# A change to a kernel

A Trainium2 kernel in raw Bass. Each change is traced through the code before it is run; then its result is given, and at the end why.

## The inputs

From the reference program:

~~~python
kernel_name = 'mk_adj_preln_d1_adj_r2_5d5061'
_drawn_inputs = setup_inputs
def setup_inputs(seed: int=0):
    np.random.seed(seed)
    _w = jnp.asarray
    def _rec_inputs():
        import jax
        import jax.numpy as jnp
        _gk = jax.random.key(seed)
        x = -0.0005207 + 1.001 * jax.random.normal(jax.random.fold_in(_gk, 1), (8, 1024, 128), jnp.float32)
        _a = jax.random.bernoulli(jax.random.fold_in(_gk, 2), 0.00195312, (8, 1024, 1024))
        _a = jnp.logical_or(_a, jnp.swapaxes(_a, -1, -2))
        _a = jnp.logical_or(_a, jnp.eye(1024, dtype=bool))
        adj = _a.astype(jnp.int32)
        return (x, adj)
    x, adj = _rec_inputs()
    def _L0_gnn_setup():
        import jax, jax.numpy as jnp
        import numpy as np
        B, N, IN_F, OUT_F, H, NUM_EDGE_TYPES = (16, 256, 128, 128, 8, 50)
        HEAD_DIM = OUT_F // H
        LN_EPS = 1e-05
        key = jax.random.key(seed)
        ks = jax.random.split(key, 8)
        x = jax.random.normal(ks[0], (B, N, IN_F), dtype=jnp.float32)
        adj = jax.random.randint(ks[1], (B, N, N), 0, 2, dtype=jnp.int32)
        edge_types = jax.random.randint(ks[2], (B, N, N), 0, NUM_EDGE_TYPES, dtype=jnp.int32)
        W = jax.random.normal(ks[3], (IN_F, OUT_F), dtype=jnp.float32) / np.sqrt(IN_F)
        a1 = jax.random.normal(ks[4], (HEAD_DIM,), dtype=jnp.float32) / np.sqrt(HEAD_DIM)
        a2 = jax.random.normal(ks[5], (HEAD_DIM,), dtype=jnp.float32) / np.sqrt(HEAD_DIM)
        edge_emb = jax.random.normal(ks[6], (NUM_EDGE_TYPES, H), dtype=jnp.float32) * 0.02
        edge_emb = edge_emb.at[0].set(0.0)
        ln_gamma = jnp.ones((OUT_F,), dtype=jnp.float32)
        ln_beta = jnp.zeros((OUT_F,), dtype=jnp.float32)
        return {'x': x, 'adj': adj, 'edge_types': edge_types, 'W': W, 'a1': a1, 'a2': a2, 'edge_emb': edge_emb, 'ln_gamma': ln_gamma, 'ln_beta': ln_beta}
    _L0_gnn_all = _L0_gnn_setup()
    _L0_gnn_in = {k: v for k, v in _L0_gnn_all.items() if k in ('W', 'a1', 'a2', 'edge_emb', 'ln_gamma', 'ln_beta')}
    del _L0_gnn_all
    return {'x': x, 'adj': adj, 'L0_gnn_W': _L0_gnn_in['W'], 'L0_gnn_a1': _L0_gnn_in['a1'], 'L0_gnn_a2': _L0_gnn_in['a2'], 'L0_gnn_edge_emb': _L0_gnn_in['edge_emb'], 'L0_gnn_ln_gamma': _L0_gnn_in['ln_gamma'], 'L0_gnn_ln_beta': _L0_gnn_in['ln_beta']}
def setup_inputs(seed=0):
    import zlib
    import numpy as np
    out = dict(_drawn_inputs(seed))
    spreads = {'L0_gnn_ln_gamma': (1.0, 0.2), 'L0_gnn_ln_beta': (0.0, 0.1)}
    factors = {'L0_gnn_edge_emb': 32.15}
    for name, (base, spread) in spreads.items():
        noise = np.random.default_rng([zlib.crc32(name.encode()), seed]).standard_normal(out[name].shape)
        drawn = base * np.exp(spread * noise) if base else spread * noise
        out[name] = jnp.asarray(drawn.astype(out[name].dtype))
    for name, factor in factors.items():
        out[name] = (out[name] * factor).astype(out[name].dtype)
    return out
~~~

## The kernel

This version passes the check below. Lines that stand in the diff are not repeated here, as marked.

~~~python
import numpy as np
import concourse.bass as bass
from concourse import mybir
from contextlib import ExitStack
F32 = mybir.dt.float32
BF16 = mybir.dt.bfloat16
FP8 = mybir.dt.float8e4
U32 = mybir.dt.uint32
U8 = mybir.dt.uint8
ALU = mybir.AluOpType
ACT = mybir.ActivationFunctionType
AX = mybir.AxisListType
def gat_block(nc, x, adj, W, a1, a2, edge_emb, gamma, beta, out):
    Bn, N, F = x.shape
    H = edge_emb.shape[1]
    DH = F // H
    P = 128
    T = N // P
    R = 4
    K = T // R
    V = DH + 1
    C = 2 * V
    PARTS = 3
    CP = PARTS * C
    PITCH = 128
    BANK = 512
    NG = 4
    SLOPE = 0.2
    EPS = 1e-5
    BIG = float(2 ** 60)
    RHO_CAP = 100.0
    DVE_UNITS = [2, 1, 1, 1, 1, 1, 1, 2]
    DVE_G = sum(DVE_UNITS)
    ACT_G = H * T - DVE_G
    s1_rows = nc.dram_tensor("s1_rows", (2, H, N), F32, kind="Internal").ap()
    ctx = ExitStack()
    with ctx:
        def sb(name, shape, dt):
            return ctx.enter_context(nc.sbuf_tensor(name, shape, dt))
        def pb(name, shape, dt):
            return ctx.enter_context(nc.psum_tensor(name, shape, dt))
# ... lines 42 to 48 stand in the diff
        w_s = sb("w_s", [P, 2 * H], F32)
        edge = sb("edge", [P, H], F32)
        gam = sb("gam", [P, F], F32)
        bet = sb("bet", [P, F], F32)
        x_ln = sb("x_ln", [P, T, F], F32)
# ... lines 54 to 67 stand in the diff
        sT = sb("sT", [H, N], F32)
        smax = sb("smax", [2 * H, 1], F32)
        smax_diag = sb("smax_diag", [2 * H, H], F32)
        m_bc = sb("m_bc", [P, H], F32)
        expo = sb("expo", [P, 3, T, H], F32)
# ... lines 73 to 80 stand in the diff
        sumg = [sb(f"sumg{p}", [P, T, H, C], F32) for p in range(2)]
        summ = [sb(f"summ{p}", [P, T, H * V], F32) for p in range(2)]
        lone = sb("lone", [P, T], F32)
        num = sb("num", [P, T * H, V], F32)
        rden = sb("rden", [P, T * H], F32)
# ... lines 86 to 100 stand in the diff
        x_res_ld = sem("x_res_ld")
        adj_ld = sem("adj_ld")
        s1_st = sem("s1_st")
        s1bc_ld = [sem(f"s1bc_ld{q}") for q in range(H // 2)]
        out_st = sem("out_st")
        ident_zero = sem("ident_zero")
        consts = sem("consts")
        waits_met = sem("waits_met")
        ws_prod = sem("ws_prod")
# ... lines 110 to 118 stand in the diff
        hrep_done = sem("hrep_done")
        s_ps = sem("s_ps")
        sT_ps = sem("sT_ps")
        s_kept = sem("s_kept")
        thr_done = sem("thr_done")
        wsum_done = sem("wsum_done")
        sT_done = sem("sT_done")
        smax_done = sem("smax_done")
        diag_done = sem("diag_done")
        m_ps = sem("m_ps")
        m_done = sem("m_done")
# ... lines 130 to 139 stand in the diff
        gen_act = sem("gen_act")
        gen_dve = sem("gen_dve")
        g_done = sem("g_done")
        acc_done = sem("acc_done")
        sumg_done = sem("sumg_done")
        mterm_ps = sem("mterm_ps")
        summ_done = sem("summ_done")
        p_sub = sem("p_sub")
        p_lone = sem("p_lone")
        p_rho = sem("p_rho")
        p_add = sem("p_add")
        p_fix = sem("p_fix")
        p_rden = sem("p_rden")
# ... lines 153 to 162 stand in the diff
        p_y = sem("p_y")
        p_out = sem("p_out")
        def nodes(ap2d):
            return ap2d.rearrange("(k p r) f -> p k r f", k=K, p=P)
        def tiles(t):
            return t.rearrange("p (k r) f -> p k r f", k=K)
        def graph(ap, b):
            return ap[b, :, :] if isinstance(b, int) else ap[bass.ds(b, 1), :, :].rearrange("a n f -> (a n) f")
# ... lines 171 to 176 stand in the diff
                batch(i * 2 + 1, 1, True, True)
                batch(i * 2 + 2, 0, True, True)
            batch(Bn - 1, 1, False, True)
        @block.sync
        def _(sp):
            sp.dma_start(x_ln[:, :, :].rearrange("p (k r) f -> p k r f", k=K), nodes(x[0, :, :])).then_inc(x_ln_ld, 16)
            sp.dma_start(w_sb[:, :], W).then_inc(const_ld, 16)
            for c, v in enumerate((a1, a2)):
                sp.dma_start(a12[:, c, :], v.rearrange("(a d) -> a d", a=1).broadcast_to([P, DH])).then_inc(const_ld, 16)
            sp.dma_start(edge[:, :], edge_emb[1:2, :].broadcast_to([P, H])).then_inc(const_ld, 16)
            for t_, v in ((gam, gamma), (bet, beta)):
                sp.dma_start(t_[:, :], v.rearrange("(a d) -> a d", a=1).broadcast_to([P, F])).then_inc(const_ld, 16)
            def scores_out(n, p):
                sp.wait_ge(sT_done, n + 1)
# ... lines 191 to 197 stand in the diff
                        settle(sp)
                    sp.dma_start(s1bc[:, 2 * q:2 * q + 2, :],
                                 s1_rows[p:p + 1, 2 * q:2 * q + 2, :].broadcast_to([P, 2, N])).then_inc(s1bc_ld[q], 16)
            def load_x_ln(n):
                sp.wait_ge(ln_done, n)
# ... lines 203 to 212 stand in the diff
                if front:
                    load_x_ln(b + 1)
                if post:
                    store_out(b - 1)
                load_x_res(b)
                if front:
                    scores_out(b + 1, 1 - p)
            each_batch(sp, batch)
            store_out(Bn - 1)
            sp.wait_ge(out_st, Bn * 16)
        @block.gpsimd
# ... lines 224 to 229 stand in the diff
            for w in wsum:
# ... lines 231 to 279 stand in the diff
                last.then_inc(wh_ps, 1)
# ... lines 281 to 314 stand in the diff
                    head(b, p, h)
# ... lines 316 to 329 stand in the diff
            def gen(b, p, h):
# ... lines 331 to 347 stand in the diff
            def h_rep(n):
                act.wait_ge(hT_done, n + 1)
# ... lines 350 to 421 stand in the diff
                dve.wait_ge(s1bc_ld[h // 2], (b + 1) * 16)
                if not (first and h < NG):
                    dve.wait_ge(acc_done, n - NG + 1)
                settle(dve)
                for j in range(DVE_UNITS[h]):
                    v.tensor_scalar(g8[:, h % NG, j // R, :, j % R], s1bc[:, h, :], thr[p][:, j, h:h + 1], None,
                                    ALU.is_gt, saturate=False).then_inc(gen_dve, 1)
            def mask_g(b, p, h):
                dve.wait_ge(gen_act, b * ACT_G + sum(T - u for u in DVE_UNITS[:h + 1]))
                dve.wait_ge(gen_dve, b * DVE_G + sum(DVE_UNITS[:h + 1]))
                v.tensor_tensor(g[:, h % NG, :, :], g[:, h % NG, :, :], mask[p][:, :, :], ALU.bitwise_and).then_inc(g_done, 1)
            def sum_parts(b, p, h):
                dve.wait_ge(acc_done, b * H + h + 1)
                v.tensor_reduce(sumg[p][:, :, h, :], acc[h % 2][:, :, 0:CP].rearrange("p t (a c) -> p t c a", a=PARTS),
                                axis=AX.X, op=ALU.add).then_inc(sumg_done, 1)
            def sum_mterm(b, p, q):
                dve.wait_ge(mterm_ps, b * (T // 2) + q + 1)
                v.tensor_reduce(summ[p][:, 2 * q:2 * q + 2, :],
                                mps[:, :, 0:PARTS * H * V].rearrange("p t (a c) -> p t c a", a=PARTS),
# ... lines 441 to 447 stand in the diff
                for t in range(T):
                    v.bn_stats(stats[:, t, :], x_ln[:, t, :]).then_inc(ln_stats, 1)
                dve.wait_ge(ln_stats, (n + 1) * T)
# ... lines 451 to 477 stand in the diff
                dve.wait_ge(smax_done, n + 1)
# ... lines 479 to 513 stand in the diff
                sg = sumg[p][:, :, :, :].rearrange("p t h c -> p (t h) c")
                sm = summ[p][:, :, :].rearrange("p t (h c) -> p (t h) c", c=V)
                r = rho[p][:, :, :].rearrange("p t (h a) -> p (t h) a", a=1).broadcast_to([P, T * H, V])
                v.tensor_scalar(lone[:, :], summ[p][:, :, DH], 0.0, None, ALU.is_equal).then_inc(p_lone, 1)
                v.tensor_tensor(num[:, :, :], sg[:, :, 0:V], r, ALU.mult).then_inc(p_rho, 1)
                dve.wait_ge(p_lone, n + 1)
                v.tensor_tensor(sm, sm, sg[:, :, V:C], ALU.subtract).then_inc(p_sub, 1)
                dve.wait_ge(p_rho, n + 1)
                dve.wait_ge(p_sub, n + 1)
                v.tensor_tensor(num[:, :, :], num[:, :, :], sm, ALU.add).then_inc(p_add, 1)
                dve.wait_ge(p_add, n + 1)
                nt = num[:, :, :].rearrange("p (t h) c -> p t (h c)", t=T)
                for t in range(T):
                    v.scalar_tensor_tensor(nt[:, t, :], wsum[p][:, :, :].rearrange("p h c -> p (h c)"), lone[:, t:t + 1],
                                           nt[:, t, :], ALU.mult, ALU.add).then_inc(p_fix, 1)
                dve.wait_ge(p_fix, (n + 1) * T)
                v.reciprocal(rden[:, :], num[:, :, DH]).then_inc(p_rden, 1)
                dve.wait_ge(p_rden, n + 1)
                v.tensor_tensor(agg[:, :, :].rearrange("p t (h c) -> p (t h) c", c=DH), num[:, :, 0:DH],
                                rden[:, :].rearrange("p (q a) -> p q a", a=1).broadcast_to([P, T * H, DH]),
                                ALU.mult).then_inc(p_agg, 1)
            def out_stats(n):
                dve.wait_ge(p_agg, n + 1)
                for t in range(T):
                    v.bn_stats(stats2[:, t, :], agg[:, t, :]).then_inc(p_stats, 1)
                dve.wait_ge(p_stats, (n + 1) * T)
# ... lines 540 to 568 stand in the diff
                                w_sb[:, :].rearrange("p (h d) -> p h d", h=H),
                                a12[:, c:c + 1, :].broadcast_to([P, H, DH]), ALU.mult).then_inc(ws_prod, 1)
            dve.wait_ge(ws_prod, 2)
            v.tensor_reduce(w_s[:, :], wa_prod[:, :, :].rearrange("p c (h d) -> p (c h) d", h=H), axis=AX.X,
                            op=ALU.add).then_inc(ws_done, 1)
# ... lines 574 to 591 stand in the diff
                    if h:
# ... lines 593 to 600 stand in the diff
                            out_stats(b - 1)
                        if h == 1:
                            out_norm(b - 1)
# ... lines 604 to 622 stand in the diff
            combine(Bn - 1, 1)
            out_stats(Bn - 1)
            out_norm(Bn - 1)
            out_elu(Bn - 1)
_INS = ['x', 'adj', 'L0_gnn_W', 'L0_gnn_a1', 'L0_gnn_a2', 'L0_gnn_edge_emb', 'L0_gnn_ln_gamma', 'L0_gnn_ln_beta']
def kernel(**inputs):
    import concourse.bacc as _bacc
    from concourse.bass_utils import run_bass_kernel_spmd as _run
    nc = _bacc.Bacc("TRN2", target_bir_lowering=False, num_devices=1)
    arrays, args = {}, []
    for name in _INS:
        a = np.ascontiguousarray(inputs[name])
        arrays[f"in_{name}_dram"] = a
        args.append(nc.dram_tensor(f"in_{name}_dram", a.shape, mybir.dt.from_np(a.dtype), kind="ExternalInput").ap())
    o = nc.dram_tensor("out_0_dram", inputs['x'].shape, F32, kind="ExternalOutput").ap()
    gat_block(nc, *args, o)
    r = _run(nc, [arrays], core_ids=[0])
    return r.results[0]["out_0_dram"]
~~~

## The check

Each version is built for the chip and then run in the instruction-level simulator with its race detector on. The run must end, and the outputs must be finite and agree with the reference within bounds. A version can fail by a data race, a semaphore race, a deadlock, NaN or inf, wrong values, a read of memory that it has not written, or a refusal by the build. The simulator fills memory that was never written with NaN and refuses most reads of bytes that still belong to an earlier tile. The race detector takes semaphore waits and drains, with what follows from them, as order. Queue order serves between TensorE's matmuls and transposes, except in the row-tile case below; on another engine it does not order a compute instruction's write after an earlier compute instruction's read, whatever the distance. It also counts as data races, when nothing orders them, two engines on one PSUM bank and 32-partition quadrant, reads included; two matmuls from different row tiles of one tiling mode into one bank and quadrant; and two Pool instructions in which different Q7 cores both read or both write the same 16 partitions, the cores being counted from each operand's start partition. A wait on an engine's compute instruction covers its earlier compute instructions. Most reads of SBUF or PSUM bytes last written under another tensor's name are refused, padding included.

## Change 1, to the kernel above

~~~diff
--- before.py
+++ after.py
@@ -42,7 +42,8 @@
         def sem(name):
             return ctx.enter_context(nc.semaphore(name))
         ident = sb("ident", [P, P], F32)
-        ones = sb("ones", [16, P], F32)
+        ones = sb("ones", [2 * H, P], F32)
+        minus_half = sb("minus_half", [P, T], F32)
         w_sb = sb("w_sb", [P, F], F32)
         a12 = sb("a12", [P, 2, DH], F32)
         wa_prod = sb("wa_prod", [P, 2, F], F32)
@@ -54,14 +55,13 @@
         x_res = sb("x_res", [P, T, F], F32)
         stats = sb("stats", [P, T, 6], F32)
         mv = sb("mv", [P, T, 2], F32)
+        var = sb("var", [P, T], F32)
         rs = sb("rs", [P, T], F32)
-        rs_t = sb("rs_t", [P, T], F32)
         xn = sb("xn", [P, T, F], F32)
         hT = sb("hT", [P, N], F32)
         hsum = sb("hsum", [P, 1], F32)
         hsum_rep = sb("hsum_rep", [P, P], F32)
-        s1n = sb("s1n", [P, T, H], F32)
-        s2n = sb("s2n", [P, T, H], F32)
+        sn = sb("sn", [P, T, 2 * H], F32)
         thr = [sb(f"thr{p}", [P, T, H], F32) for p in range(2)]
         bigs2 = [sb(f"bigs2{p}", [P, T, H], F32) for p in range(2)]
         wsum = [sb(f"wsum{p}", [P, H, V], F32) for p in range(2)]
@@ -73,8 +73,7 @@
         bd = sb("bd", [P, 2, T, H], F32)
         rho = [sb(f"rho{p}", [P, T, H], F32) for p in range(2)]
         s1bc = sb("s1bc", [P, H, N], F32)
-        xf = sb("xf", [P, T * H, C], F32)
-        xp = [sb(f"xp{p}", [P, T, H, PARTS, C], BF16) for p in range(2)]
+        xp = [sb(f"xp{p}", [P, T, H, PARTS, C], F32) for p in range(2)]
         adj8 = sb("adj8", [P, T, N], U8)
         mask = [sb(f"mask{p}", [P, K, N], U32) for p in range(2)]
         g = sb("g", [P, NG, K, N], U32)
@@ -86,15 +85,17 @@
         agg = sb("agg", [P, T, F], F32)
         stats2 = sb("stats2", [P, T, 6], F32)
         mv2 = sb("mv2", [P, T, 2], F32)
+        var2 = sb("var2", [P, T], F32)
         rs2 = sb("rs2", [P, T], F32)
-        rs2_t = sb("rs2_t", [P, T], F32)
         e_out = sb("e_out", [P, T, F], F32)
-        y = sb("y", [P, T, F], F32)
         acc = [pb(f"acc{q}", [P, T, PITCH], F32) for q in range(2)]
         mps = pb("mps", [P, 2, BANK], F32)
         fps = pb("fps", [P, 2 * BANK], F32)
+        mps_flat = mps[:, :, :].rearrange("p a c -> p (a c)")
         g8 = g[:, :, :, :].bitcast(FP8).rearrange("p n k (i r) -> p n k i r", r=R)
         mask8 = [m[:, :, :].bitcast(FP8).rearrange("p k (i r) -> p k i r", r=R) for m in mask]
+        xp16 = [q[:, :, :, :, :].bitcast(BF16).rearrange("p t h a (c w) -> p t h a c w", w=2)[:, :, :, :, :, 1]
+                for q in xp]
         adj_w = adj8[:, :, :].bitcast(F32)
         const_ld = sem("const_ld")
         x_ln_ld = sem("x_ln_ld")
@@ -110,9 +111,8 @@
         ws_done = sem("ws_done")
         ln_stats = sem("ln_stats")
         ln_mv = sem("ln_mv")
-        ln_ln = sem("ln_ln")
-        ln_rs0 = sem("ln_rs0")
-        ln_newton = sem("ln_newton")
+        ln_var = sem("ln_var")
+        ln_rs = sem("ln_rs")
         ln_done = sem("ln_done")
         hT_ps = sem("hT_ps")
         hT_done = sem("hT_done")
@@ -130,10 +130,8 @@
         expo_step = sem("expo_step")
         exp_done = sem("exp_done")
         wh_ps = sem("wh_ps")
-        xf_done = sem("xf_done")
-        hi_done = sem("hi_done")
+        values_done = sem("values_done")
         rest1 = sem("rest1")
-        mid_done = sem("mid_done")
         xp_done = sem("xp_done")
         mask_ps = sem("mask_ps")
         mask_done = sem("mask_done")
@@ -153,10 +151,8 @@
         p_agg = sem("p_agg")
         p_stats = sem("p_stats")
         p_mv = sem("p_mv")
-        p_ln = sem("p_ln")
-        p_rs0 = sem("p_rs0")
-        p_newton = sem("p_newton")
-        p_norm = sem("p_norm")
+        p_var = sem("p_var")
+        p_rs = sem("p_rs")
         p_gam = sem("p_gam")
         p_z = sem("p_z")
         p_exp = sem("p_exp")
@@ -171,6 +167,8 @@
         block = ctx.enter_context(nc.Block())
         def settle(eng):
             eng.sem_inc(waits_met, 1)
+        def is_zero(n):
+            return isinstance(n, int) and n == 0
         def each_batch(eng, batch):
             batch(0, 0, True, False)
             with eng.Fori(0, Bn // 2 - 1) as i:
@@ -191,7 +189,7 @@
                 sp.dma_start(s1_rows[p, :, :], sT[:, :]).then_inc(s1_st, 16)
                 sp.wait_ge(s1_st, (n + 1) * 16)
                 for q in range(H // 2):
-                    if not (isinstance(n, int) and n == 0):
+                    if not is_zero(n):
                         sp.wait_ge(gen_act, (n - 1) * ACT_G + ACT_G - sum(T - u for u in DVE_UNITS[2 * q + 2:]))
                         settle(sp)
                         sp.wait_ge(gen_dve, (n - 1) * DVE_G + sum(DVE_UNITS[:2 * q + 2]))
@@ -203,10 +201,10 @@
                 sp.dma_start(tiles(x_ln[:, :, :]), nodes(graph(x, n))).then_inc(x_ln_ld, 16)
             def store_out(n):
                 sp.wait_ge(p_out, n + 1)
-                sp.dma_start(nodes(graph(out, n)), tiles(y[:, :, :])).then_inc(out_st, 16)
+                sp.dma_start(nodes(graph(out, n)), tiles(x_res[:, :, :])).then_inc(out_st, 16)
             def load_x_res(n):
-                if not (isinstance(n, int) and n == 0):
-                    sp.wait_ge(p_y, n)
+                if not is_zero(n):
+                    sp.wait_ge(out_st, n * 16)
                 sp.dma_start(tiles(x_res[:, :, :]), nodes(graph(x, n))).then_inc(x_res_ld, 16)
             scores_out(0, 0)
             def batch(b, p, front, post):
@@ -224,6 +222,7 @@
         def _(pool):
             pool.memset(ident[:, :], 0.0).then_inc(ident_zero, 1)
             pool.memset(ones[:, :], 1.0).then_inc(consts, 1)
+            pool.memset(minus_half[:, :], -0.5).then_inc(consts, 1)
             pool.wait_ge(ident_zero, 1)
             pool.affine_select(out=ident[:, :], in_=ident[:, :], compare_op=ALU.not_equal, fill=1.0, base=0,
                                pattern=[[-1, P]], channel_multiplier=1).then_inc(consts, 1)
@@ -231,49 +230,61 @@
                 pool.memset(w[:, :, DH:V], float(N)).then_inc(consts, 1)
             def load_adj(n):
                 pool.dma_start(tiles(adj8[:, :, :]), nodes(graph(adj, n))).then_inc(adj_ld, 16)
+            def inverse_roots(n, var_done, var_, rs_, done):
+                pool.wait_ge(var_done, n + 1)
+                pool.tensor_tensor(rs_[:, :], var_[:, :], minus_half[:, :], ALU.pow).then_inc(done, 1)
             load_adj(0)
-            pool.wait_ge(mask_ps, K)
-            load_adj(1)
-            with pool.Fori(2, Bn) as n:
-                pool.wait_ge(mask_ps, n * K)
-                load_adj(n)
+            inverse_roots(0, ln_var, var, rs, ln_rs)
+            def batch(b, p, front, post):
+                if front:
+                    pool.wait_ge(mask_ps, (b + 1) * K)
+                    load_adj(b + 1)
+                if post:
+                    inverse_roots(b - 1, p_var, var2, rs2, p_rs)
+                if front:
+                    inverse_roots(b + 1, ln_var, var, rs, ln_rs)
+            each_batch(pool, batch)
+            inverse_roots(Bn - 1, p_var, var2, rs2, p_rs)
         @block.tensor
         def _(pe):
-            pe.wait_ge(consts, 4)
+            pe.wait_ge(consts, 5)
             def mask_transpose(n, k):
-                if k == 0:
+                if k:
+                    pe.wait_ge(mask_done, n * K + k)
+                else:
                     pe.wait_ge(adj_ld, (n + 1) * 16)
-                    if not (isinstance(n, int) and n == 0):
-                        pe.wait_ge(xf_done, n)
-                else:
-                    pe.wait_ge(mask_done, n * K + k)
-                for t in range(T):
-                    last = nc.tensor.transpose(fps[:, t * P:(t + 1) * P], adj_w[:, t, k * P:(k + 1) * P], ident[:, :])
+                    if not is_zero(n):
+                        pe.wait_ge(summ_done, n * (T // 2))
+                for t in range(T):
+                    last = nc.tensor.transpose(mps_flat[:, t * P:(t + 1) * P], adj_w[:, t, k * P:(k + 1) * P], ident[:, :])
                 last.then_inc(mask_ps, 1)
             def h_transpose(n):
                 pe.wait_ge(ln_done, n + 1)
-                pe.wait_ge(mask_done, (n + 1) * K)
+                if not is_zero(n):
+                    pe.wait_ge(values_done, n * 4)
                 for t in range(T):
                     last = nc.tensor.transpose(fps[:, t * P:(t + 1) * P], xn[:, t, :], ident[:, :])
                 last.then_inc(hT_ps, 1)
             def scores(n):
                 pe.wait_ge(hT_done, n + 1)
-                if isinstance(n, int) and n == 0:
-                    pe.wait_ge(ws_done, 1)
-                else:
-                    pe.wait_ge(summ_done, n * (T // 2))
-                for t in range(T):
-                    nc.tensor.matmul(mps[:, 0, t * 2 * H:(t + 1) * 2 * H], hT[:, t * P:(t + 1) * P], w_s[:, :],
+                if is_zero(n):
+                    pe.wait_ge(ws_done, 2)
+                for t in range(T):
+                    nc.tensor.matmul(fps[:, t * 2 * H:(t + 1) * 2 * H], hT[:, t * P:(t + 1) * P], w_s[:, :],
                                      start=True, stop=True)
                 pe.wait_ge(hrep_done, n + 1)
-                nc.tensor.matmul(mps[:, 0, P:2 * P], hsum_rep[:, :], w_sb[:, :], start=True, stop=True).then_inc(s_ps, 1)
-                for c in range(2):
-                    last = nc.tensor.matmul(fps[0:2 * H, c * BANK:(c + 1) * BANK], w_s[:, :],
-                                            hT[:, c * BANK:(c + 1) * BANK], start=True, stop=True)
+                nc.tensor.matmul(fps[:, P:2 * P], hsum_rep[:, :], w_sb[:, :], start=True, stop=True).then_inc(s_ps, 1)
+            def scores_by_row(n):
+                pe.wait_ge(s_kept, (n + 1) * 2)
+                pe.wait_ge(wsum_done, n + 1)
+                for t in range(T):
+                    last = nc.tensor.transpose(fps[0:2 * H, t * P:(t + 1) * P], sn[:, t, :], ident[:, :])
                 last.then_inc(sT_ps, 1)
-            def max_and_values(n):
+            def largest(n):
                 pe.wait_ge(diag_done, n + 1)
-                nc.tensor.matmul(mps[:, 1, 0:H], ones[:, :], smax_diag[:, :], start=True, stop=True).then_inc(m_ps, 1)
+                nc.tensor.matmul(fps[:, 0:H], ones[:, :], smax_diag[:, :], start=True, stop=True).then_inc(m_ps, 1)
+            def node_values(n):
+                pe.wait_ge(m_done, n + 1)
                 for t in range(T):
                     last = nc.tensor.matmul(fps[:, t * F:(t + 1) * F], hT[:, t * P:(t + 1) * P], w_sb[:, :],
                                             start=True, stop=True)
@@ -281,34 +292,37 @@
             def head(b, p, h):
                 n = b * H + h
                 pe.wait_ge(g_done, n + 1)
-                if h >= 2 or not (isinstance(b, int) and b == 0):
+                if h >= 2 or not is_zero(b):
                     pe.wait_ge(sumg_done, n - 1)
                 settle(pe)
                 for t in range(T):
                     for j in range(T):
-                        last = nc.tensor.matmul(acc[h % 2][:, t, 0:CP], g8[:, h % NG, j // R, t * P:(t + 1) * P, j % R],
-                                                xp[p][:, j, h, :, :].rearrange("p a c -> p (a c)"),
+                        last = nc.tensor.matmul(acc[h % 2][:, t, 0:CP].rearrange("p (a c) -> p a c", a=PARTS),
+                                                g8[:, h % NG, j // R, t * P:(t + 1) * P, j % R],
+                                                xp16[p][:, j, h, :, :],
                                                 start=(j == 0), stop=(j == T - 1))
                 last.then_inc(acc_done, 1)
             def mterm(b, p, q):
                 if q:
                     pe.wait_ge(summ_done, b * (T // 2) + q)
                 else:
-                    pe.wait_ge(m_done, b + 1)
+                    pe.wait_ge(mask_done, (b + 1) * K)
                 settle(pe)
                 for c in range(2):
                     t = 2 * q + c
                     for j in range(T):
                         last = nc.tensor.matmul(mps[:, c, 0:PARTS * H * V],
                                                 mask8[p][:, j // R, t * P:(t + 1) * P, j % R],
-                                                xp[p][:, j, :, :, V:C].rearrange("p h a c -> p a h c"),
+                                                xp16[p][:, j, :, :, V:C].rearrange("p h a c -> p a h c"),
                                                 start=(j == 0), stop=(j == T - 1))
                 last.then_inc(mterm_ps, 1)
+            h_transpose(0)
+            scores(0)
+            scores_by_row(0)
+            largest(0)
+            node_values(0)
             for k in range(K):
                 mask_transpose(0, k)
-            h_transpose(0)
-            scores(0)
-            max_and_values(0)
             def batch(b, p, front, post):
                 pe.wait_ge(xp_done, b + 1)
                 for h in range(H):
@@ -316,14 +330,18 @@
                     if h < T // 2:
                         mterm(b, p, h)
                     if front:
-                        if h < K:
-                            mask_transpose(b + 1, h)
+                        if h == 1:
+                            h_transpose(b + 1)
+                        elif h == 2:
+                            scores(b + 1)
                         elif h == 3:
-                            h_transpose(b + 1)
+                            scores_by_row(b + 1)
                         elif h == 4:
-                            scores(b + 1)
+                            largest(b + 1)
+                            mask_transpose(b + 1, 0)
                         elif h == 5:
-                            max_and_values(b + 1)
+                            node_values(b + 1)
+                            mask_transpose(b + 1, 1)
             each_batch(pe, batch)
         @block.scalar
         def _(act):
@@ -331,17 +349,14 @@
                 n = b * H + h
                 first = isinstance(b, int) and b == 0
                 act.wait_ge(s1bc_ld[h // 2], (b + 1) * 16)
+                if h == 0:
+                    act.wait_ge(thr_done, (b + 1) * 2)
                 if not (first and h < NG):
                     act.wait_ge(acc_done, n - NG + 1)
                 settle(act)
                 for j in range(DVE_UNITS[h], T):
                     nc.scalar.activation(g8[:, h % NG, j // R, :, j % R], s1bc[:, h, :], ACT.Relu,
                                          bias=bigs2[p][:, j, h:h + 1], scale=BIG, saturate=False).then_inc(gen_act, 1)
-            def ln_log(n):
-                act.wait_ge(ln_mv, (n + 1) * (T + 1))
-                nc.scalar.activation(rs_t[:, :], rs[:, :], ACT.Ln).then_inc(ln_ln, 1)
-                act.wait_ge(ln_ln, n + 1)
-                nc.scalar.activation(rs_t[:, :], rs_t[:, :], ACT.Exp, scale=-0.5).then_inc(ln_rs0, 1)
             def h_out(n):
                 act.wait_ge(hT_ps, n + 1)
                 nc.scalar.activation(hT[:, :], fps[:, :], ACT.Relu, accum_out=hsum[:, :]).then_inc(hT_done, 1)
@@ -350,72 +365,42 @@
                 nc.scalar.activation(hsum_rep[:, :], hsum[:, :].broadcast_to([P, P]), ACT.Copy).then_inc(hrep_done, 1)
             def rows_out(n):
                 act.wait_ge(sT_ps, n + 1)
-                if not (isinstance(n, int) and n == 0):
+                if not is_zero(n):
                     act.wait_ge(s1_st, n * 16)
                 nc.scalar.activation(sT[:, :], fps[0:H, :], ACT.Copy).then_inc(sT_done, 1)
             def exps(n, p):
                 act.wait_ge(expo_step, (n + 1) * 4)
                 nc.scalar.activation(bd[:, :, :, :], expo[:, 0:2, :, :], ACT.Exp).then_inc(exp_done, 1)
                 nc.scalar.activation(rho[p][:, :, :], expo[:, 2, :, :], ACT.Exp).then_inc(exp_done, 1)
-            def part(n, p, which, after, done):
-                act.wait_ge(after, n + 1 if which else (n + 1) * 4)
-                nc.scalar.activation(xp[p][:, :, :, which, :].rearrange("p t h c -> p (t h) c"), xf[:, :, :],
-                                     ACT.Copy).then_inc(done, 1)
-            def out_log(n):
-                act.wait_ge(p_mv, (n + 1) * (T + 1))
-                nc.scalar.activation(rs2_t[:, :], rs2[:, :], ACT.Ln).then_inc(p_ln, 1)
-                act.wait_ge(p_ln, n + 1)
-                nc.scalar.activation(rs2_t[:, :], rs2_t[:, :], ACT.Exp, scale=-0.5).then_inc(p_rs0, 1)
             def out_exp(n):
-                act.wait_ge(p_z, n + 1)
+                act.wait_ge(p_z, (n + 1) * T)
                 nc.scalar.activation(e_out[:, :, :], agg[:, :, :], ACT.Exp, bias=1.0).then_inc(p_exp, 1)
-            ln_log(0)
             h_out(0)
             h_rep(0)
             rows_out(0)
             exps(0, 0)
-            part(0, 0, 0, xf_done, hi_done)
-            part(0, 0, 1, rest1, mid_done)
-            act.wait_ge(thr_done, 2)
             gen(0, 0, 0)
+            gen(0, 0, 1)
             def batch(b, p, front, post):
                 for h in range(H):
-                    if post:
-                        if h == 1:
-                            out_log(b - 1)
-                        if h == 2:
-                            out_exp(b - 1)
-                    if front:
-                        if h == 3:
-                            ln_log(b + 1)
-                            h_out(b + 1)
-                            h_rep(b + 1)
-                        if h == 5:
-                            rows_out(b + 1)
-                        if h == 6:
-                            exps(b + 1, 1 - p)
-                            part(b + 1, 1 - p, 0, xf_done, hi_done)
-                        if h == 7:
-                            part(b + 1, 1 - p, 1, rest1, mid_done)
-                            act.wait_ge(thr_done, (b + 2) * 2)
-                            gen(b + 1, 1 - p, 0)
-                    if h < H - 1:
-                        gen(b, p, h + 1)
+                    if front and h == 2:
+                        h_out(b + 1)
+                        h_rep(b + 1)
+                    if front and h == 4:
+                        rows_out(b + 1)
+                    if h < H - 2:
+                        gen(b, p, h + 2)
+                    elif front:
+                        gen(b + 1, 1 - p, h + 2 - H)
+                    if post and h == 2:
+                        out_exp(b - 1)
+                    if front and h == 5:
+                        exps(b + 1, 1 - p)
             each_batch(act, batch)
-            out_log(Bn - 1)
             out_exp(Bn - 1)
         @block.vector
         def _(dve):
             v = nc.vector
-            def newton(step, n, r, var, t2):
-                v.tensor_tensor(t2, r, r, ALU.mult).then_inc(step, 1)
-                dve.wait_ge(step, n * 4 + 1)
-                v.tensor_tensor(t2, t2, var, ALU.mult).then_inc(step, 1)
-                dve.wait_ge(step, n * 4 + 2)
-                v.tensor_scalar(t2, t2, -0.5, 1.5, ALU.mult, ALU.add).then_inc(step, 1)
-                dve.wait_ge(step, n * 4 + 3)
-                v.tensor_tensor(r, r, t2, ALU.mult).then_inc(step, 1)
-                dve.wait_ge(step, n * 4 + 4)
             def gen(b, p, h):
                 n = b * H + h
                 first = isinstance(b, int) and b == 0
@@ -441,7 +426,7 @@
                                 axis=AX.X, op=ALU.add).then_inc(summ_done, 1)
             def mask_out(n, p, k):
                 dve.wait_ge(mask_ps, n * K + k + 1)
-                v.tensor_scalar(mask[p][:, k, :], fps[:, :].bitcast(U32), 3, None,
+                v.tensor_scalar(mask[p][:, k, :], mps_flat.bitcast(U32), 3, None,
                                 ALU.logical_shift_left).then_inc(mask_done, 1)
             def ln_in(n):
                 dve.wait_ge(x_ln_ld, (n + 1) * 16)
@@ -451,27 +436,26 @@
                 settle(dve)
                 for t in range(T):
                     v.bn_aggr(mv[:, t, :], stats[:, t, :]).then_inc(ln_mv, 1)
-                dve.wait_ge(ln_mv, n * (T + 1) + T)
-                v.tensor_scalar(rs[:, :], mv[:, :, 1], EPS, None, ALU.add).then_inc(ln_mv, 1)
+                dve.wait_ge(ln_mv, (n + 1) * T)
+                v.tensor_scalar(var[:, :], mv[:, :, 1], EPS, None, ALU.add).then_inc(ln_var, 1)
             def ln_out(n):
-                dve.wait_ge(ln_rs0, n + 1)
-                newton(ln_newton, n, rs_t[:, :], rs[:, :], stats[:, :, 0])
-                if not (isinstance(n, int) and n == 0):
+                dve.wait_ge(ln_rs, n + 1)
+                if not is_zero(n):
                     dve.wait_ge(hT_ps, n)
                 for t in range(T):
-                    last = v.tensor_scalar(xn[:, t, :], x_ln[:, t, :], mv[:, t, 0:1], rs_t[:, t:t + 1],
+                    last = v.tensor_scalar(xn[:, t, :], x_ln[:, t, :], mv[:, t, 0:1], rs[:, t:t + 1],
                                            ALU.subtract, ALU.mult)
                 last.then_inc(ln_done, 1)
             def keep_scores(n, p):
                 dve.wait_ge(s_ps, n + 1)
-                s = mps[:, 0, 0:2 * H * T].rearrange("p (t c) -> p t c", t=T)
-                v.tensor_tensor(s2n[:, :, :], s[:, :, H:2 * H],
+                s = fps[:, 0:2 * H * T].rearrange("p (t c) -> p t c", t=T)
+                v.tensor_tensor(sn[:, :, H:2 * H], s[:, :, H:2 * H],
                                 edge[:, :].rearrange("p (a h) -> p a h", a=1).broadcast_to([P, T, H]), ALU.add).then_inc(s_kept, 1)
-                v.tensor_copy(s1n[:, :, :], s[:, :, 0:H]).then_inc(s_kept, 1)
-                v.tensor_copy(wsum[p][:, :, 0:DH], mps[:, 0, P:2 * P].rearrange("p (h c) -> p h c", h=H)).then_inc(wsum_done, 1)
+                v.tensor_copy(sn[:, :, 0:H], s[:, :, 0:H]).then_inc(s_kept, 1)
+                v.tensor_copy(wsum[p][:, :, 0:DH], fps[:, P:2 * P].rearrange("p (h c) -> p h c", h=H)).then_inc(wsum_done, 1)
                 dve.wait_ge(s_kept, (n + 1) * 2)
-                v.tensor_scalar(thr[p][:, :, :], s2n[:, :, :], -1.0, None, ALU.mult).then_inc(thr_done, 1)
-                v.tensor_scalar(bigs2[p][:, :, :], s2n[:, :, :], BIG, None, ALU.mult).then_inc(thr_done, 1)
+                v.tensor_scalar(thr[p][:, :, :], sn[:, :, H:2 * H], -1.0, None, ALU.mult).then_inc(thr_done, 1)
+                v.tensor_scalar(bigs2[p][:, :, :], sn[:, :, H:2 * H], BIG, None, ALU.mult).then_inc(thr_done, 1)
             def row_max(n):
                 dve.wait_ge(sT_done, n + 1)
                 v.reduce_max(smax[:, :], fps[0:2 * H, :], axis=AX.X).then_inc(smax_done, 1)
@@ -479,35 +463,32 @@
                 v.tensor_scalar(smax_diag[:, :], ident[0:2 * H, H:2 * H], smax[:, 0:1], None, ALU.mult).then_inc(diag_done, 1)
             def exponents(n):
                 dve.wait_ge(m_ps, n + 1)
-                v.tensor_tensor(m_bc[:, :], mps[:, 1, 0:H], edge[:, :], ALU.add).then_inc(m_done, 1)
+                v.tensor_copy(m_bc[:, :], fps[:, 0:H]).then_inc(m_done, 1)
                 dve.wait_ge(m_done, n + 1)
                 m = m_bc[:, :].rearrange("p (a h) -> p a h", a=1).broadcast_to([P, T, H])
-                if not (isinstance(n, int) and n == 0):
+                if not is_zero(n):
                     dve.wait_ge(exp_done, n * 2)
-                v.tensor_tensor(expo[:, 0, :, :], s2n[:, :, :], m, ALU.subtract).then_inc(expo_step, 1)
-                v.tensor_tensor(expo[:, 2, :, :], s1n[:, :, :], m, ALU.add).then_inc(expo_step, 1)
+                v.tensor_tensor(expo[:, 0, :, :], sn[:, :, H:2 * H], m, ALU.subtract).then_inc(expo_step, 1)
+                v.tensor_tensor(expo[:, 2, :, :], sn[:, :, 0:H], m, ALU.add).then_inc(expo_step, 1)
                 dve.wait_ge(expo_step, n * 4 + 2)
                 v.tensor_scalar(expo[:, 1, :, :], expo[:, 0, :, :], SLOPE, None, ALU.mult).then_inc(expo_step, 1)
                 v.tensor_scalar(expo[:, 2, :, :], expo[:, 2, :, :], RHO_CAP, 1.0 - SLOPE, ALU.min, ALU.mult).then_inc(expo_step, 1)
-            def values(n):
+            def values(n, p):
                 dve.wait_ge(wh_ps, n + 1)
-                if not (isinstance(n, int) and n == 0):
-                    dve.wait_ge(xp_done, n)
                 dve.wait_ge(exp_done, n * 2 + 2)
                 wh = fps[:, :].rearrange("p (q c) -> p q c", c=DH)
+                q = xp[p][:, :, :, 0, :].rearrange("p t h c -> p (t h) c")
                 for c in range(2):
                     f = bd[:, c, :, :].rearrange("p t (h a) -> p (t h) a", a=1)
-                    v.tensor_tensor(xf[:, :, c * V:c * V + DH], wh, f.broadcast_to([P, T * H, DH]), ALU.mult).then_inc(xf_step, 1)
-                    last = v.tensor_copy(xf[:, :, c * V + DH:(c + 1) * V], f)
-                    last.then_inc(xf_done, 1) if False else last.then_inc(xf_step, 1)
-            def split1(n, p):
-                dve.wait_ge(hi_done, n + 1)
-                v.tensor_tensor(xf[:, :, :], xf[:, :, :], xp[p][:, :, :, 0, :].rearrange("p t h c -> p (t h) c"),
-                                ALU.subtract).then_inc(rest1, 1)
-            def split2(n, p):
-                dve.wait_ge(mid_done, n + 1)
-                v.tensor_tensor(xp[p][:, :, :, 2, :].rearrange("p t h c -> p (t h) c"), xf[:, :, :],
-                                xp[p][:, :, :, 1, :].rearrange("p t h c -> p (t h) c"), ALU.subtract).then_inc(xp_done, 1)
+                    v.tensor_tensor(q[:, :, c * V:c * V + DH], wh, f.broadcast_to([P, T * H, DH]), ALU.mult).then_inc(values_done, 1)
+                    v.tensor_copy(q[:, :, c * V + DH:(c + 1) * V], f).then_inc(values_done, 1)
+            def split(n, p):
+                w = [xp[p][:, :, :, a, :].rearrange("p t h c -> p (t h) c") for a in range(PARTS)]
+                up = [xp16[p][:, :, :, a, :].rearrange("p t h c -> p (t h) c") for a in range(PARTS)]
+                dve.wait_ge(values_done, (n + 1) * 4)
+                v.tensor_tensor(w[1], w[0], up[0], ALU.subtract).then_inc(rest1, 1)
+                dve.wait_ge(rest1, n + 1)
+                v.tensor_tensor(w[2], w[1], up[1], ALU.subtract).then_inc(xp_done, 1)
             def combine(n, p):
                 dve.wait_ge(sumg_done, (n + 1) * H)
                 dve.wait_ge(summ_done, (n + 1) * (T // 2))
@@ -540,29 +521,24 @@
                 settle(dve)
                 for t in range(T):
                     v.bn_aggr(mv2[:, t, :], stats2[:, t, :]).then_inc(p_mv, 1)
-                dve.wait_ge(p_mv, n * (T + 1) + T)
-                v.tensor_scalar(rs2[:, :], mv2[:, :, 1], EPS, None, ALU.add).then_inc(p_mv, 1)
+                dve.wait_ge(p_mv, (n + 1) * T)
+                v.tensor_scalar(var2[:, :], mv2[:, :, 1], EPS, None, ALU.add).then_inc(p_var, 1)
             def out_norm(n):
-                dve.wait_ge(p_rs0, n + 1)
-                newton(p_newton, n, rs2_t[:, :], rs2[:, :], stats2[:, :, 0])
-                for t in range(T):
-                    v.tensor_scalar(agg[:, t, :], agg[:, t, :], mv2[:, t, 0:1], rs2_t[:, t:t + 1],
-                                    ALU.subtract, ALU.mult).then_inc(p_norm, 1)
-                dve.wait_ge(p_norm, (n + 1) * T)
-                gb = [c[:, :].rearrange("p (a f) -> p a f", a=1).broadcast_to([P, T, F]) for c in (gam, bet)]
-                v.tensor_tensor(agg[:, :, :], agg[:, :, :], gb[0], ALU.mult).then_inc(p_gam, 1)
-                dve.wait_ge(p_gam, n + 1)
-                v.tensor_tensor(agg[:, :, :], agg[:, :, :], gb[1], ALU.add).then_inc(p_z, 1)
+                for t in range(T):
+                    v.scalar_tensor_tensor(agg[:, t, :], agg[:, t, :], mv2[:, t, 0:1], gam[:, :], ALU.subtract,
+                                           ALU.mult).then_inc(p_gam, 1)
+                dve.wait_ge(p_rs, n + 1)
+                dve.wait_ge(p_gam, (n + 1) * T)
+                for t in range(T):
+                    v.scalar_tensor_tensor(agg[:, t, :], agg[:, t, :], rs2[:, t:t + 1], bet[:, :], ALU.mult,
+                                           ALU.add).then_inc(p_z, 1)
             def out_elu(n):
-                dve.wait_ge(p_z, n + 1)
+                dve.wait_ge(p_z, (n + 1) * T)
                 dve.wait_ge(x_res_ld, (n + 1) * 16)
-                if not (isinstance(n, int) and n == 0):
-                    dve.wait_ge(out_st, n * 16)
-                v.scalar_tensor_tensor(y[:, :, :], agg[:, :, :], -1.0, x_res[:, :, :], ALU.max, ALU.add).then_inc(p_y, 1)
+                v.scalar_tensor_tensor(x_res[:, :, :], agg[:, :, :], -1.0, x_res[:, :, :], ALU.max, ALU.add).then_inc(p_y, 1)
                 dve.wait_ge(p_y, n + 1)
                 dve.wait_ge(p_exp, n + 1)
-                v.scalar_tensor_tensor(y[:, :, :], e_out[:, :, :], 1.0, y[:, :, :], ALU.min, ALU.add).then_inc(p_out, 1)
-            xf_step = xf_done
+                v.scalar_tensor_tensor(x_res[:, :, :], e_out[:, :, :], 1.0, x_res[:, :, :], ALU.min, ALU.add).then_inc(p_out, 1)
             dve.wait_ge(const_ld, 6 * 16)
             for c in range(2):
                 v.tensor_tensor(wa_prod[:, c, :].rearrange("p (h d) -> p h d", h=H),
@@ -574,18 +550,21 @@
             v.tensor_scalar(bet[:, :], bet[:, :], -1.0, None, ALU.add).then_inc(ws_done, 1)
             dve.wait_ge(ws_done, 2)
             ln_in(0)
-            for k in range(K):
-                mask_out(0, 0, k)
             ln_out(0)
             keep_scores(0, 0)
             row_max(0)
             exponents(0)
-            values(0)
-            split1(0, 0)
-            split2(0, 0)
             gen(0, 0, 0)
+            values(0, 0)
+            split(0, 0)
+            for k in range(K):
+                mask_out(0, 0, k)
             def batch(b, p, front, post):
                 for h in range(H):
+                    if front and h == 3:
+                        keep_scores(b + 1, 1 - p)
+                    if front and h == 5:
+                        exponents(b + 1)
                     if h < H - 1:
                         gen(b, p, h + 1)
                     mask_g(b, p, h)
@@ -593,8 +572,6 @@
                         sum_parts(b, p, h - 1)
                     if 0 < h <= T // 2:
                         sum_mterm(b, p, h - 1)
-                    if front and h < K + 1 and h:
-                        mask_out(b + 1, 1 - p, h - 1)
                     if post:
                         if h == 0:
                             combine(b - 1, 1 - p)
@@ -604,19 +581,18 @@
                         if h == 3:
                             out_elu(b - 1)
                     if front:
-                        if h == 2:
+                        if h == 0:
                             ln_in(b + 1)
-                        if h == 3:
+                        if h == 1:
                             ln_out(b + 1)
-                        if h == 5:
-                            keep_scores(b + 1, 1 - p)
+                        if h == 4:
                             row_max(b + 1)
+                        if h in (5, 6):
+                            mask_out(b + 1, 1 - p, h - 5)
                         if h == 6:
-                            exponents(b + 1)
-                            values(b + 1)
+                            values(b + 1, 1 - p)
                         if h == 7:
-                            split1(b + 1, 1 - p)
-                            split2(b + 1, 1 - p)
+                            split(b + 1, 1 - p)
                             gen(b + 1, 1 - p, 0)
                 sum_parts(b, p, H - 1)
             each_batch(dve, batch)
~~~

### Trace

1. Hunks in order.
 - `ones` is now [16,128]; `minus_half` [128,8], `var`, `var2` and `sn` are new.
 - `xf`, `y`, `rs_t`, `rs2_t`, `s1n` and `s2n` go. `xp` becomes F32, with `xp16` a view of its high halves.
 - `mps_flat` takes the mask transposes. `fps` takes scores, row scores, maximum and values.
 - Semaphores become `ln_var`, `ln_rs`, `values_done`, `p_var` and `p_rs`.
 - SP: `x_res` is both residual and output, guarded by `out_st`.
 - Pool: `pow` roots; `consts` reaches 5.
 - PE: new order, new waits.
 - ACT: gens run two heads ahead; Ln and the parts are gone.
 - DVE: new `values`, `split`, `out_norm`; mask work moves to h=5,6.

2. SBUF space in bytes per partition.
 - Constants through `w_s` and `edge`: 512+512+32+512+128+1024+64+32 = 2816.
 - `gam`, `bet`, `x_ln`, `x_res`: 9216, giving 12032. `stats`, `mv`, `var`, `rs`: 320. `xn`, `hT`: 8192. `hsum`, `hsum_rep`, `sn`: 1028, giving 21572.
 - `thr`, `bigs2`, `wsum`: 2112. `sT`: 4096. Small maxima: 68. `expo`, `bd`, `rho`: 1792, giving 29640.
 - `s1bc` 32768, `xp` 2·26112, `adj8` 8192, `mask` 16384, `g` 32768, giving 171976.
 - `sumg` 17408, `summ` 8704, `lone`/`num`/`rden` 4640, `agg` 4096, output statistics 320, `e_out` 4096: total 211240.
 - The Trainium skill on SBUF leaves about 208 KiB = 212992. The sum leaves about 1,600 bytes, enough for small padding. PSUM stays at 2+2+2+2 banks.

3. Does `fps` get overwritten too early?
 - For n=1, `h_transpose` waits `values_done` 4, the last DVE readers.
 - `scores` waits `hT_done`. `scores_by_row` waits `s_kept` and `wsum_done`, both DVE reads.
 - `row_max` waits `sT_done`, so ACT and DVE do not meet in the bank. `largest` waits `diag_done`; `node_values` waits `m_done`.
 Each handover has its semaphore.

4. Does `mps` have the same cover?
 - `mask_transpose(n,0)` waits `summ_done >= 4n`; k=1 waits `mask_done >= 2n+1`.
 - `mterm(b,p,0)` waits `mask_done >= 2(b+1)`; later q wait `summ_done`. `mask_out(b+1)` rewrites `mask[1-p]` after `sum_parts(b-1,7)` and the `summ_done` waits finished all its readers.

5. Values. DVE writes F32 into part 0, and `xp16` takes the high bf16 of each word. `w[0]-up[0]` is exact, then `w[1]-up[1]`; three 8-bit pieces carry the 24-bit significand. The moving view [128,3,34] matches the `p (a c)` output. `split` waits `values_done` 4(n+1), then `rest1`; PE waits `xp_done`. The high halves are written before any read.

6. Edge shift: `sn[:, :, H:2H]` already holds the edge term, so `row_max` yields max plus edge and `m_bc` is a plain copy. `thr` and `bigs2` use the same sum. In `out_norm`, (agg-mean)·gam, then ·rs2+bet equals the former order. `m_bc`, `expo` and `rho` stay consistent.

7. Can the new order deadlock? Middle batch b.
 - DVE h=0 issues `p_var` for b-1, then `ln_var` for b+1. Pool serves them in that order, after `mask_ps >= 2(b+1)`, already reached in the previous batch.
 - DVE h=1 takes `p_rs`, then `ln_rs`. PE h=1 transposes, ACT h=2 evacuates, PE h=2 scores, DVE h=3 keeps them.
 - PE h=3 gives rows, ACT h=4 copies, DVE h=4 reduces, PE h=4 gives the maximum, DVE h=5 copies it, PE h=5 gives values, DVE h=6 uses them.
 - ACT h=6 runs `gen(b+1,0)`, needing `acc_done` 8b+5, head 4. SP needs gens of b already issued.
 - Prelude: Pool serves root 0 before any `mask_ps` wait; `mask_transpose(0,1)` meets `mask_out(0,0,0)` after `split`. The last batch has `front` false.
 No cycle.

8. `x_res`: `load_x_res(b)` waits `out_st` 16b after `store_out(b-1)` waited `p_out`. `out_elu(b-1)` uses `x_res_ld` 16b from the prior batch. The second in-place step waits `p_y`. The last store follows `p_out` 8.

9. Buffers moved in time: `keep_scores(b+1)` at h=3 writes `wsum[1-p]`, which `combine(b-1)` read at h=0 with a `p_fix` wait. `rs` is rewritten only after `ln_var`, which follows the DVE reads; `var` only after `ln_rs`. `hT` is rewritten after the next `hT_ps`, covering `node_values`.

10. Is `minus_half` ordered for Pool? It is memset, then an `affine_select` and two memsets follow, then `pool.wait_ge(ln_var, 1)` and the `pow`. No wait covers `consts`. Both instructions span partitions 0-127, so each Q7 core reads what it wrote. The Trainium skill on GPSIMD requires a wait only where a different core wrote. The check names write-after-read as unserved by queue order; this is read after write, three instructions apart.

11. Is `mask[0]` ordered for `mask_g(0,0,0)`? In the prelude `gen(0,0,0)` now precedes `mask_out(0,0,1)`, so `gen_dve >= 2` does not cover the mask write. Between them stands `gen(0,0,1)`, one DVE instruction. The Trainium skill on VectorE measured that one intervening DVE op removes the stale read. In later batches `gen(b+1,0)` follows `mask_out`, so the `gen_dve` wait covers it. This is the thinnest place.

12. Legality: Pool `tensor_tensor` with `pow` is all in SBUF. `values` has one PSUM input. `pe.wait_ge(consts, 5)` matches 1+1+1+2 increments. `ws_done` 2 matches its two increments.

13. Forecast: no certain fault. The riskiest accesses are the batch-0 `mask[0]` read, ordered by the DVE queue with `gen(0,0,1)` between, and `minus_half` on Pool. If the detector refuses such reads, a data race comes first; the likelier outcome is a pass.

Verdict before the run: it passes the check (chance of passing: 66 in 100).

### Result

The version failed with a data race.

~~~text
RaceCondition: Single-core race (core 0)
READ(minus_half) without proper synchronization with prior op WRITE(minus_half) which is Pool instruction #7, but this READ is only synchronized with Pool instructions through #5.
Prior Instruction I-242 :  PL Memset out=[dt.float32@minus_half_set:[[8, 128], [1, 8]]] mode=Const constant=3204448256  update:S[consts]++1
Current Instruction I-251 :  PL TensorTensor wait:S[ln_var]>=1 out=[dt.float32@rs_set:[[8, 128], [1, 8]]] in=[dt.float32@var_set:[[8, 128], [1, 8]], dt.float32@minus_half_set:[[8, 128], [1, 8]]] op=AluOpType.pow  update:S[ln_rs]++1
~~~

## Trying a fix

Step 10 considered this read and excused it: the `pow` I-251 waits only `ln_var`, covering Pool through #5, while the `minus_half` memset is #7. Pool needs a `consts` wait for 5 first. Step 11 names the same slip: `mask_g(0,0,0)` reads `mask[0]` unwaited; DVE needs `mask_done` at K.

~~~diff
--- before.py
+++ after.py
@@ -235,4 +235,5 @@
                 pool.tensor_tensor(rs_[:, :], var_[:, :], minus_half[:, :], ALU.pow).then_inc(done, 1)
             load_adj(0)
+            pool.wait_ge(consts, 5)
             inverse_roots(0, ln_var, var, rs, ln_rs)
             def batch(b, p, front, post):
@@ -560,4 +561,5 @@
             for k in range(K):
                 mask_out(0, 0, k)
+            dve.wait_ge(mask_done, K)
             def batch(b, p, front, post):
                 for h in range(H):
~~~

All five `consts` increments precede the new Pool wait, so it ends and orders the memset before every `pow`, loop included. The `mask_done` wait counts the two prelude `mask_out` increments, already issued, so it cannot block either. Later batches keep their `gen_dve` cover. No space is added. What remains is a fault elsewhere in the large reordering that the first message hid; the traced handovers look closed. Chance of passing: 83 in 100.

The patched version passed the check.

The pass confirms that the `consts` wait cures the reported fault for the check; it was not run on a chip. The cover through #5 does not come from `ln_var`, as the try has it: it comes from Pool's own `pool.wait_ge(ident_zero, 1)`, which counts the memset of `ident`, two memsets before that of `minus_half`. The `mask_done` wait orders a pair that the printed code leaves unordered, but no run tested that hunk alone. The patch keeps the whole change. It gives up a little freedom at the start: Pool waits for its own memsets, and DVE for its last mask write, once each. A `mask_done` wait in `mask_g` at `h == 0` would serve too.

## Why change 1 failed

The rule is the check's own: its detector takes semaphore waits and drains, with what follows from them, as order; queue order serves between TensorE's matmuls and transposes, except in the row-tile case, and not between compute instructions of Pool or of DVE. It decides both pairs, the Pool read after a Pool write and the DVE read of `mask[0]` after a DVE write.

Before the change Pool did no `pow`, and the prelude's `gen(0, 0, 0)` stood after both `mask_out` calls, so the `gen_dve` wait covered them. The Pool roots from batch 1 on are covered through `mask_ps`, since PE had waited for `consts`.

A chip is likely unharmed on Pool: both operands start at partition 0, so each core reads its own writes, and the Trainium skill on GPSIMD states the stale read for partitions that a different core wrote.

On a chip. Only the checker objects to this; by the code and the pages no harm to the result on a chip follows (not run).

The trace in hindsight. Step 10 found the exact pair and wrote "No wait covers `consts`", then closed it because the check's text names only write-after-read as unserved by queue order. That silence was taken as permission. Following `ln_var` back through DVE shows neither a wait nor a drain that starts from the memset.

Step 11 made a like error. It used a chip measurement, one intervening DVE op, to settle a checker question. The `mask_out(0, 0, 0)` half is covered through `mask_ps`, because PE waits for `mask_done` before the second transposes; the `mask_out(0, 0, 1)` half is not. The patched version closes it with `dve.wait_ge(mask_done, K)` after the prelude's loop. By the code this is a second race, but no run showed it alone.

To carry over. When a change adds a constant written and read on one non-TensorE engine, or moves a producer past the instruction whose semaphore used to cover it, trace a semaphore chain from that write to its first read, batch 0 included. Intervening instructions may spare a chip, but they are not order for this detector.
